# A change to a kernel

A Trainium2 kernel in raw Bass. Each change is traced through the code before it is run; then its result is given, and at the end why.

## The inputs

From the reference program:

~~~python
kernel_name = 'mk_flamingo_gated_d2_seqx_r8_4b876e'
~~~

The reference program's inputs, by name, type and shape:

~~~text
x: float32 [16, 128, 128]
ctx_1024: float32 [16, 77, 128]
g_xattn: float32 [2]
g_ffn: float32 [2]
L0_xattn_W: float32 [128, 128]
L0_xattn_b: float32 [128]
L0_ffn_input_ids: int32 [2, 64]
L0_ffn_gate_w: float32 [16, 128]
L0_ffn_gate_b: float32 [16]
L0_ffn_w13: float32 [16, 128, 128]
L0_ffn_w2: float32 [16, 128, 64]
L0_ffn_w13_s: float32 [128, 128]
L0_ffn_w2_s: float32 [128, 64]
L1_xattn_Wq: float32 [128, 128]
L1_xattn_bq: float32 [128]
L1_xattn_Wk: float32 [128, 128]
L1_xattn_bk: float32 [128]
L1_xattn_Wv: float32 [128, 128]
L1_xattn_bv: float32 [128]
L1_xattn_Wo: float32 [128, 128]
L1_xattn_bo: float32 [128]
L1_ffn_router_w: float32 [8, 128]
L1_ffn_up_proj: float32 [8, 128, 256]
L1_ffn_down_proj: float32 [8, 128, 128]
~~~

## The kernel

This version passes the check below. Parts that the changes do not touch are left out, as marked.

~~~python
from contextlib import ExitStack
import concourse.bass as bass
from concourse import mybir
F32 = mybir.dt.float32
F32R = mybir.dt.float32r
ALU = mybir.AluOpType
ACT = mybir.ActivationFunctionType
AX = mybir.AxisListType.X
P = 128
NB = 16
S = 77
GB = 4
NG = NB // GB
GT = GB * P
GS = GB * S
NH, HD = 16, 8
HG = 4
NHG = NH // HG
HK = NH * S
NU = 2
UH = NH // NU
UK = UH * S
UD = UH * HD
CU = -(-UK // P)
NC = NU * CU
VW = 3 * HD
EPS = 1e-5
START = 1
LOW = -1e30
GONE = -3e30
SUB_EXP = (0, 3)
BIAS_EXP = (1, 2)
QSCALE = float(HD) ** -0.5
def chunk_rows(c):
    return min(P, UK - c % CU * P)
def chunk_col(c):
    return c // CU * UK + c % CU * P
def chunk_head(c):
    return c % CU * P // S
def value_pieces():
    out = []
    for h in range(NH):
        k = 0
        while k < S:
            at = h % UH * S + k
            n = min(S - k, P - at % P)
            out.append((h, h // UH * CU + at // P, at % P, k, n))
            k += n
    return out
class Moe:
    def __init__(self, name, phase, experts, topk, units, shared, scale, x_base, lo_base, route_base):
        self.name, self.phase, self.E, self.K = name, phase, experts, topk
        self.units, self.shared, self.scale = units, shared, scale
        self.W = experts + 8 - topk
        self.x_base, self.lo_base, self.route_base = x_base, lo_base, route_base
def flamingo(nc, x, ctx, g_xattn, g_ffn, w0, b0, gate_w, gate_b, w13, w2, w13_s, w2_s,
             wq, bq, wk, bk, wv, bv, wo, bo, router_w, up, down, ident, vs_seed, out):
    with ExitStack() as stack:
        at = [16512]
        def sb(name, shape, dt=F32, offset=None):
            size = 4
            for n in shape[1:]:
                size *= n
            if offset is None:
                offset = at[0]
                at[0] += -(-size // 32) * 32
            place[name] = offset
            return nc.alloc_sbuf_tensor_at(name, shape, dt, offset=offset)
        place = {}
        def psum(name, shape=(P, 512)):
            return stack.enter_context(nc.psum_tensor(name, list(shape), F32))
        def sem(name):
            return stack.enter_context(nc.semaphore(name))
        X = sb("X", [P, NB * P])
        xh = sb("xh", [P, 2 * GT], F32R)
        xl = sb("xl", [P, 2 * GT], F32R)
        xf = sb("xf", [P, GT], F32, place["xl"])
        KS = sb("KS", [P, NB * HK], F32R)
        wraw = sb("wraw", [P, 4, P], F32, place["KS"])
        w13raw = sb("w13raw", [P, 17 * P], F32, place["KS"] + 16 * P)
        w2raw = sb("w2raw", [P, NB * 64 + 128], F32, place["KS"] + 16 * P + 4 * 17 * P)
        VS = sb("VS", [P, NB, NC * VW])
        WBH = sb("WBH", [P, 17 * P], F32R)
        WBL = sb("WBL", [P, 17 * P], F32R)
        UPH = sb("UPH", [P, 8 * 2 * P], F32R, place["WBH"])
        UPL = sb("UPL", [P, 8 * 2 * P], F32R, place["WBL"])
        W2T = sb("W2T", [P, 9, P])
        sg = sb("sg", [P, 2, GT])
        hb = sb("hb", [P, 2, GT])
        hs = sb("hs", [64, GT])
        PX = sb("PX", [P, 2, HK], F32, place["sg"])
        kr = sb("kr", [P, NHG, NB * S])
        QS = sb("QS", [P, NHG * GT], F32R, place["kr"])
        VX = sb("VX", [P, 2 * NC * P + 320], F32, place["kr"] + 4 * NHG * GT)
        CN = sb("CN", [P, NB, P])
        upraw = sb("upraw", [P, 8 * 2 * P], F32, place["CN"])
        cT = sb("cT", [P, NB * S])
        downw = sb("downw", [P, 8, P], F32, place["cT"])
        MT = sb("MT", [P, NB * S + 48])
        pt = sb("pt", [P, NC * P], F32, place["MT"])
        Vn = sb("Vn", [P, NB, P])
        bctx = sb("bctx", [1, NB * S])
        ct = sb("ct", [P, GT], F32R, place["bctx"])
        selB = sb("selB", [P, 16, 64], F32R, place["Vn"])
        selD = sb("selD", [16, 8], F32R)
        RK = sb("RK", [P, NHG, 6, 32], F32R)
        RQ = sb("RQ", [P, NHG, 5, 32], F32R, None)
        I = sb("I", [P, P])
        xn = sb("xn", [P, GT])
        WX = sb("WX", [P, 3, P])
        WQH = sb("WQH", [P, P], F32R)
        WQL = sb("WQL", [P, P], F32R)
        W0 = sb("W0", [P, P])
        graw = sb("graw", [24, P])
        GWH = sb("GWH", [P, 24], F32R)
        GWL = sb("GWL", [P, 24], F32R)
        kf = sb("kf", [P, GS], F32, place["sg"])
        kh = sb("kh", [P, GS], F32R, place["sg"] + 1 * 1280)
        kl = sb("kl", [P, GS], F32R, place["sg"] + 2 * 1280)
        PA = sb("PA", [P, GS], F32, place["sg"] + 3 * 1280)
        ptA = sb("ptA", [S, GT], F32, place["sg"] + 4 * 1280)
        qf = sb("qf", [P, GT], F32, place["W2T"])
        qh = sb("qh", [P, GT], F32R, place["W2T"] + 4 * GT)
        qf0 = sb("qf0", [P, GT], F32, place["MT"])
        qh0 = sb("qh0", [P, GT], F32R, place["MT"] + 4 * GT)
        sumT = sb("sumT", [P, P], F32, place["Vn"])
        recT = sb("recT", [P, P], F32, place["Vn"] + 4 * P)
        OTs = sb("OTs", [P, P], F32, place["Vn"] + 8 * P)
        bvr = sb("bvr", [P, P])
        tgbo = sb("tgbo", [P, P])
# ... lines 131 to 142 left out
        cmx = sb("cmx", [P, NHG, HG])
        lgT = sb("lgT", [16, GT], F32, place["bctx"] + 4 * GT)
        ql = sb("ql", [P, GT], F32R, place["lgT"])
        lgt = sb("lgt", [P, GB, 16])
        score = sb("score", [P, GB, 16])
        valsB = sb("valsB", [P, GB, 20])
        valsD = sb("valsD", [P, GB, 14])
        repB = sb("repB", [P, GB, 20])
        repD = sb("repD", [P, GB, 14])
        top = sb("top", [P, GB, 8])
        keepB = sb("keepB", [P, GB, 8])
        keepD = sb("keepD", [P, GB, 8])
        rsm = sb("rsm", [P, 2, GB])
        comb = sb("comb", [P, GB, 16])
        CH = sb("CH", [P, GB, 32], F32R)
        assert at[0] <= 229344, at[0]
        bank = [psum(f"bank{i}") for i in range(5)]
        Ybank = psum("Ybank", (P, 2 * 512))
        Tb = psum("Tb")
        bC = [Ybank[:, 0:GT], Ybank[:, GT:2 * GT], bank[4], Tb]
        bOut = [bank[3], Ybank[:, GT:2 * GT]]
        bR0 = [Ybank[:, 0:GT], Tb[:]]
        bVn = [Ybank[:, 0:GT], Ybank[:, GT:2 * GT], bank[3], bank[4]]
        Gb, Ub, Cb = bank[0:2], bank[2:4], bank[4]
        in_id, in_ctx, in_x0, in_x, in_small, in_w, in_w0, in_b0, in_gw, in_col = map(sem, (
            "in_id", "in_ctx", "in_x0", "in_x", "in_small", "in_w", "in_w0", "in_b0", "in_gw", "in_col"))
        gw_hi, sel_rdy = sem("gw_hi"), sem("sel_rdy")
        in_w13, in_w2, in_up, in_seed, in_vs = map(sem, ("in_w13", "in_w2", "in_up", "in_seed", "in_vs"))
        built = sem("built")
        d_set = sem("d_set")
        tg_rdy = sem("tg_rdy")
        su_mm, su_a, su_d = map(sem, ("su_mm", "su_a", "su_d"))
        stats, aggr, var_rdy, rstd_rdy, xn_rdy, xnT, xh_rdy, xl_rdy, x_done = map(sem, (
            "stats", "aggr", "var_rdy", "rstd_rdy", "xn_rdy", "xnT", "xh_rdy", "xl_rdy", "x_done"))
        a_sc, a_max, a_exp, a_ptr, a_ptc, a_sum, a_rec, a_r, a_pv = map(sem, (
            "a_sc", "a_max", "a_exp", "a_ptr", "a_ptc", "a_sum", "a_rec", "a_r", "a_pv"))
        v_mm, v_done, k_mm, k_f, k_h, k_l, rk_mm, kr_done, ks_done = map(sem, (
            "v_mm", "v_done", "k_mm", "k_f", "k_h", "k_l", "rk_mm", "kr_done", "ks_done"))
        route = {n: sem("route_" + n) for n in (
            "mm", "act", "lgT", "exp", "mx", "sub", "score", "vals", "top", "keep", "rep", "msk", "w", "sum", "rec",
            "comb", "hi", "lo", "tr", "rdy")}
        q_mm, q_f, q_h, q_l, qs_mm, qs_done, bo_add = map(sem, (
            "q_mm", "q_f", "q_h", "q_l", "qs_mm", "qs_done", "bo_add"))
        c_sc, c_mx, c_sub, c_exp, c_tr, c_ev, c_pv, c_sum, c_rs, c_norm, c_wo, c_fin = map(sem, (
            "c_sc", "c_mx", "c_sub", "c_exp", "c_tr", "c_ev", "c_pv", "c_sum", "c_rs", "c_norm", "c_wo", "c_fin"))
        vs_zero, vx_rdy, wo_rdy = sem("vs_zero"), sem("vx_rdy"), sem("wo_rdy")
        sh_up, sh_silu, sh_hid = map(sem, ("sh_up", "sh_silu", "sh_hid"))
        up_split, centred = sem("up_split"), sem("centred")
        stored = sem("stored")
        mB = Moe("B", 1, 16, 4, 8, 1, 2.5, 4, 0, 0)
        mD = Moe("D", 3, 8, 2, 8, 0, 1.0, 8, 8, 4)
        for m in (mB, mD):
            m.g_done, m.u_done = sem(m.name + "_gate"), sem(m.name + "_up")
            m.c_done, m.dn = sem(m.name + "_spread"), sem(m.name + "_down")
            m.s_done, m.t2 = sem(m.name + "_silu"), sem(m.name + "_gated")
            m.h_done = sem(m.name + "_hidden")
        mB.wh, mB.wl, mB.wd, mB.sel, mB.vals, mB.rep, mB.keep = WBH, WBL, W2T, selB, valsB, repB, keepB
        mD.wh, mD.wl, mD.wd, mD.sel, mD.vals, mD.rep, mD.keep = UPH, UPL, downw, selD, valsD, repD, keepD
        mB.gcol, mB.ucol = (lambda k: k * P), (lambda k: (8 + k) * P)
        mD.gcol, mD.ucol = (lambda k: 2 * k * P), (lambda k: (2 * k + 1) * P)
        mB.gw, mD.gw = 0, 16
        mB.crow, mD.crow = 96, 0
        mB.spread = lambda k: selB[96:P, 2 * k:2 * k + 2, :].rearrange("p e i -> p (e i)")
        mD.spread = lambda k: selD[:, k:k + 1].to_broadcast([16, P])
        mB.tg, mD.tg = 2, 3
        passed = {e: sem(f"passed_{n}") for e, n in (
            (nc.vector, "dve"), (nc.tensor, "pe"), (nc.gpsimd, "pool"))}
        def wait_apart(eng, semaphore, value):
            eng.wait_ge(semaphore, value)
            eng.sem_inc(passed[eng], 1)
        def slot(g):
            return (g % 2) * GT
        def used(g, k):
            return not (isinstance(g, int) and g == 0 and k < 2)
        pieces = value_pieces()
        block = stack.enter_context(nc.Block())
        @block.sync
        def _(sp):
            def load_x(g, signal):
                sp.dma_start(X[:, g * GT:(g + 1) * GT].rearrange("p (b d) -> p b d", b=GB),
                             x[g * GB:(g + 1) * GB].rearrange("b t d -> t b d")).then_inc(signal, 16)
# ... lines 224 to 244 left out
            sp.wait_ge(v_done, NG)
            for h, c, row, key, n in pieces:
                col = c * VW + (h % UH - chunk_head(c)) * HD
                sp.dma_start(VS[row:row + n, :, col:col + HD],
                             Vn[key:key + n, :, h * HD:(h + 1) * HD]).then_inc(in_vs, 16)
            sp.wait_ge(a_pv, START + NG)
            sp.wait_ge(rk_mm, START + NG * NHG)
# ... lines 252 to 256 left out
                sp.dma_start(VX[:, n * NC * P:(n + 1) * NC * P], vs_seed).then_inc(in_seed, 16)
            for g in range(NG):
                sp.wait_ge(x_done, START + mD.x_base + g + 1)
                sp.dma_start(out[g * GB:(g + 1) * GB].rearrange("b t d -> t b d"),
                             X[:, g * GT:(g + 1) * GT].rearrange("p (b d) -> p b d", b=GB)).then_inc(stored, 16)
            sp.wait_ge(stored, 16 * NG)
        @block.gpsimd
        def _(pool):
            nc.gpsimd.memset(mhalf[:], -0.5)
            nc.gpsimd.memset(valsB[:], LOW)
            nc.gpsimd.memset(valsD[:], LOW)
            nc.gpsimd.memset(keepB[:], LOW)
            nc.gpsimd.memset(keepD[:], LOW)
            nc.gpsimd.memset(RK[:].bitcast(F32), 0.0)
            nc.gpsimd.memset(RQ[:].bitcast(F32), 0.0)
            nc.gpsimd.memset(ones[:], 1.0).then_inc(built, 1)
            pool.dma_start(graw[0:16, :], gate_w).then_inc(in_gw, 16)
            pool.dma_start(graw[16:24, :], router_w).then_inc(in_gw, 16)
            pool.dma_start(cols[:, 0:1], b0.unsqueeze(1)).then_inc(in_b0, 16)
            for dst, src in ((tg[:, 0:2], g_xattn), (tg[:, 2:4], g_ffn)):
                pool.dma_start(dst, src.partition_broadcast(P)).then_inc(in_small, 16)
            def inv_std(n):
                pool.wait_ge(var_rdy, n)
                nc.gpsimd.tensor_tensor(rstd[:], ve[:], mhalf[:], ALU.pow).then_inc(rstd_rdy, 1)
            def spread_keys(g, split_terms):
                for s in split_terms:
                    keys = kr[:, s, bass.ds(g * GS, GS)].rearrange("p (b k) -> p b k", b=GB)
                    dst = KS[:, bass.ds(g * (GB * HK), GB * HK)].rearrange(
                        "p (b s h k) -> p b s h k", b=GB, s=NHG, h=HG)[:, :, s]
                    for h in range(HG):
                        nc.gpsimd.tensor_tensor(dst[:, :, h], keys,
                                                mask4[:, h:h + 1].unsqueeze(2).to_broadcast([P, GB, S]),
                                                ALU.mult).then_inc(ks_done, 1)
            pool.wait_ge(built, 1)
            inv_std(1)
            for dst, src in ((bvr[:], bv), (tgbo[:], bo), (gbr[:], gate_b)):
                pool.dma_start(dst, src.partition_broadcast(P)).then_inc(in_small, 16)
            nc.gpsimd.memset(VS[:], 0.0).then_inc(vs_zero, 1)
            with pool.Fori(1, NG - 1) as g:
                inv_std(g + 1)
# ... lines 297 to 313 left out
            def split_up(n):
                part = bass.ds(n * 512, 512)
                nc.gpsimd.tensor_copy(UPH[:, part], upraw[:, part]).then_inc(up_split, 1)
                wait_apart(pool, up_split, 2 * n + 1)
                nc.gpsimd.tensor_tensor(UPL[:, part], upraw[:, part], UPH[:, part].bitcast(F32),
                                        ALU.subtract).then_inc(up_split, 1)
            def add_bo(g):
                wait_apart(pool, xn_rdy, 2 * NG + g + 1)
                xg = X[:, bass.ds(g * GT, GT)].rearrange("p (b d) -> p b d", b=GB)
                nc.gpsimd.tensor_tensor(xg, xg, tgbo[:].unsqueeze(1).to_broadcast([P, GB, P]),
                                        ALU.add).then_inc(bo_add, 1)
            def norm_apply(n, g):
                wait_apart(pool, xnT, n - 1)
                rows = [xn[:].rearrange("p (b d) -> p b d", b=GB),
                        X[:, bass.ds(g * GT, GT)].rearrange("p (b d) -> p b d", b=GB)]
                nc.gpsimd.tensor_tensor(rows[0], rows[1], mv[:, :, 0:1].to_broadcast([P, GB, P]),
                                        ALU.subtract).then_inc(centred, 1)
                wait_apart(pool, centred, n - 2 * NG - 1)
                nc.gpsimd.tensor_tensor(rows[0], rows[0], rstd[:].unsqueeze(2).to_broadcast([P, GB, P]),
                                        ALU.mult).then_inc(xn_rdy, 1)
# ... lines 334 to 348 left out
            def c_body(g, last):
                for t in range(GB):
                    if not (last and t == GB - 1):
                        place_values(GB * g + t + 1, (t + 1) % 2)
                    if t == 0:
                        add_bo(g)
                    if t == 1:
                        split_up(g)
                    if t == GB - 1 and not last:
                        inv_std(2 * NG + 3 + g)
                        norm_apply(2 * NG + 3 + g, (g + 2) % NG)
            pool.wait_ge(in_seed, 32)
            pool.wait_ge(in_vs, 16 * len(pieces))
            place_values(0, 0, first=True)
            inv_std(2 * NG + 2)
            norm_apply(2 * NG + 2, 1)
            pool.wait_ge(mB.dn, START + NG * mB.units)
            pool.wait_ge(in_up, 32)
            with pool.Fori(0, NG - 1) as g:
# ... lines 368 to 372 left out
        def _(pe):
# ... lines 374 to 390 left out
            for g in range(NG):
                pe.wait_ge(su_a, g + 1)
                mm(bank[g][:, 0:GS], W0[:], cT[:, g * GS:(g + 1) * GS], start=True, stop=True).then_inc(su_mm, 1)
            pe.wait_ge(in_b0, 16)
            for g in range(NG):
# ... lines 396 to 411 left out
            def norm_T(n):
                pe.wait_ge(xn_rdy, n)
                for t in range(GB):
                    i = tr(Tb[:, t * P:(t + 1) * P], xn[:, t * P:(t + 1) * P], I[:])
                i.then_inc(xnT, 1)
# ... lines 417 to 434 left out
            def a_scores(g):
                pe.wait_ge(xh_rdy, g + 1)
                mm(Ybank[:, bass.ds(slot(g), GS)], ones[0:1, :], bctx[0:1, bass.ds(g * GS, GS)], start=True, stop=False,
                   skip_group_check=True)
                for t in range(GB):
                    i = mm(Ybank[:, bass.ds(slot(g) + t * S, S)], xf[:, t * P:(t + 1) * P],
                           MT[:, bass.ds(g * GS + t * S, S)], start=False, stop=t == GB - 1, skip_group_check=True)
                i.then_inc(a_sc, 1)
            def a_keys(g):
                mm(bK[:, 0:GS], WX[:, 0, :], cT[:, bass.ds(g * GS, GS)], start=True, stop=True).then_inc(k_mm, 1)
            def a_repeat(g, terms):
                if terms[0] == 0:
                    pe.wait_ge(k_l, g + 1)
                for s in terms:
                    pe.wait_ge(kr_done, START + NHG * g + max(0, s - 1))
                    mm(bV[s % 2][:, 0:GS], RK[:, s, 2:6, :].rearrange("p a b -> p (a b)"), kh[:], start=True, stop=False)
                    mm(bV[s % 2][:, 0:GS], RK[:, s, 0:4, :].rearrange("p a b -> p (a b)"), kl[:],
                       start=False, stop=True).then_inc(rk_mm, 1)
            def a_probs_T(g):
                pe.wait_ge(a_exp, g + 1)
                pe.wait_ge(a_ptc, START + g)
                for t in range(GB):
                    i = tr(bT[0:S, t * P:(t + 1) * P], PA[:, t * S:(t + 1) * S], I[:])
                i.then_inc(a_ptr, 1)
            def a_mix(g):
                pe.wait_ge(a_ptc, START + g + 1)
                pe.wait_ge(x_done, START + g)
                for t in range(GB):
                    i = mm(bO[:, t * P:(t + 1) * P], ptA[:, t * P:(t + 1) * P],
                           CN[0:S, bass.ds(g * GB + t, 1), :].rearrange("p a d -> p (a d)"), start=True, stop=True)
                i.then_inc(a_pv, 1)
# ... lines 466 to 472 left out
            def a_body(g, scores, norm):
                if scores:
                    a_scores(g + 1)
                a_mix(g)
                if norm:
                    norm_T(g + 3)
                a_repeat(g, (0, 1))
                a_probs_T(g + 1)
                a_keys(g + 1)
                a_repeat(g, (2, 3))
            def split3(dst, w, col, xs, inc):
                for n, (wp, xp) in enumerate(((w[0], xh), (w[0], xl), (w[1], xh))):
                    i = mm(dst, wp[:, col:col + P], xp[:, bass.ds(xs, GT)], start=n == 0, stop=n == 2)
                i.then_inc(inc, 1)
            def m_gate(m, g, k):
                split3(Gb[k % 2][:], (m.wh, m.wl), m.gcol(k), slot(g), m.g_done)
            def m_linear(m, g, k):
                split3(Ub[k % 2][:], (m.wh, m.wl), m.ucol(k), slot(g), m.u_done)
            def m_up(m, g, k, ring=True):
                if ring:
                    pe.wait_ge(m.t2, m.units * g + k - 1)
                if k == 0:
                    pe.wait_ge(xl_rdy, m.lo_base + g + 1)
                m_gate(m, g, k)
                m_linear(m, g, k)
            def m_spread(m, g, k):
                pe.wait_ge(m.h_done, START + m.units * g + k)
                if k == 0:
                    pe.wait_ge(route["rdy"], m.route_base + g + 1)
                mm(Cb[:], m.spread(k), ct[m.crow:m.crow + 2 * m.E, :], start=True, stop=True).then_inc(m.c_done, 1)
            def m_down(m, g, k):
                if k == m.units:
                    wait_apart(pe, sh_hid, g + 1)
                else:
                    wait_apart(pe, m.h_done, START + m.units * g + k + 1)
                if k == 0:
                    pe.wait_ge(x_done, START + m.x_base + g - 1)
                rows = slice(0, 64) if k == m.units else slice(0, P)
                for t in range(GB):
                    lhs = hs[rows, t * P:(t + 1) * P] if k == m.units else hb[:, k % 2, t * P:(t + 1) * P]
                    i = mm(Ybank[:, bass.ds(slot(g) + t * P, P)], lhs, m.wd[rows, k, :],
                           start=(k == 0 and t == 0), stop=k == m.units - 1, skip_group_check=True)
                if k < m.units:
                    i.then_inc(m.dn, 1)
            def m_logits(m, g):
                pe.wait_ge(xl_rdy, m.lo_base + g + 1)
                for n, (wp, xp) in enumerate(((GWH, xh), (GWH, xl), (GWL, xh))):
                    i = mm(Tb[0:m.E, :], wp[:, m.gw:m.gw + m.E], xp[:, bass.ds(slot(g), GT)], start=n == 0, stop=n == 2)
                i.then_inc(route["mm"], 1)
            def m_logits_T(m, g):
                wait_apart(pe, route["act"], m.route_base + g + 1)
                for t in range(GB):
                    i = tr(Tb[:, t * m.E:(t + 1) * m.E], lgT[0:m.E, t * P:(t + 1) * P], I[0:m.E, 0:m.E])
                i.then_inc(route["lgT"], 1)
            def m_route_T(m, g):
                pe.wait_ge(route["lo"], m.route_base + g + 1)
                for t in range(GB):
                    i = tr(Tb[0:2 * m.E, t * P:(t + 1) * P], CH[:, t, 0:2 * m.E].bitcast(F32), I[:])
                i.then_inc(route["tr"], 1)
            def m_body(m, g, nxt, then=None):
                more = nxt is not None and nxt[1] is m
                m_spread(m, g, 0)
                route_next = nxt is not None and nxt[1] is not None
                for k in range(m.units):
                    if k == m.units - 1 and route_next:
                        m_route_T(nxt[1], nxt[2])
                    if k + 2 < m.units:
                        m_up(m, g, k + 2)
                    elif more:
                        m_up(m, g + 1, k + 2 - m.units)
                    if k == 0 and m.shared:
                        split3(Tb[:], (m.wh, m.wl), 2 * m.units * P, slot(g), sh_up)
                    if k + 1 < m.units:
                        m_spread(m, g, k + 1)
                    if k == 4 and route_next:
                        m_logits_T(nxt[1], nxt[2])
                    m_down(m, g, k)
                    if k == 1 and m.shared:
                        m_down(m, g, m.units)
                    if k == 1 and nxt is not None:
                        norm_T(nxt[0])
                    if k == 3 and route_next:
                        m_logits(nxt[1], nxt[2])
                    if then:
                        then(k)
            a_probs_T(0)
            a_keys(0)
            with pe.Fori(0, NG - 2) as g:
                a_body(g, True, True)
            pe.wait_ge(sel_rdy, 1)
            a_body(NG - 2, True, True)
            m_logits(mB, 0)
            a_mix(NG - 1)
            m_logits_T(mB, 0)
            a_repeat(NG - 1, range(NHG))
            m = mB
            pe.wait_ge(kr_done, START + NG * NHG)
            m_up(m, 0, 0, ring=False)
            m_route_T(m, 0)
            m_up(m, 0, 1, ring=False)
            pe.wait_ge(x_done, START + NG)
            m_body(m, 0, (NG + 2, m, 1))
            with pe.Fori(1, NG - 1) as g:
                m_body(m, g, (NG + g + 2, m, g + 1))
            bS3 = [bank[0], bank[1], bank[2], bank[0]]
            bP = [bank[4], Ybank[:, 0:GT], bank[4]]
            def c_query(g):
                pe.wait_ge(xl_rdy, NG + g + 1)
                for n, (wp, xp) in enumerate(((WQH, xh), (WQH, xl), (WQL, xh))):
                    i = mm(Tb[:], wp[:], xp[:, bass.ds(slot(g), GT)], start=n == 0, stop=n == 2)
                i.then_inc(q_mm, 1)
            def c_repeat(g, s):
                if s == 0:
                    pe.wait_ge(q_l, g + 1)
                pe.wait_ge(qs_done, NHG * g + s)
                mm(Tb[:], RQ[:, s, 1:5, :].rearrange("p a b -> p (a b)"), qh[:], start=True, stop=False)
                mm(Tb[:], RQ[:, s, 0:4, :].rearrange("p a b -> p (a b)"), ql[:],
                   start=False, stop=True).then_inc(qs_mm, 1)
            def c_repeat_first(s):
                if s == 0:
                    pe.wait_ge(q_l, 1)
                if s >= 2:
                    pe.wait_ge(qs_done, s - 1)
                mm(bR0[s % 2], RQ[:, s, 1:5, :].rearrange("p a b -> p (a b)"), qh0[:], start=True, stop=False)
                mm(bR0[s % 2], RQ[:, s, 0:4, :].rearrange("p a b -> p (a b)"), ql[:],
                   start=False, stop=True).then_inc(qs_mm, 1)
            def c_scores(g, t, s, first=False):
# ... lines 600 to 602 left out
                if s == 0:
                    pe.wait_ge(c_sub, len(SUB_EXP) * n)
                if s == 1 and not (t == 0 and first):
                    pe.wait_ge(c_exp, NHG * n - 1)
                if s == 3:
                    pe.wait_ge(c_sub, len(SUB_EXP) * n + 1)
                q = QS[:, s * GT + t * P:s * GT + (t + 1) * P]
                mm(bS3[s][:, 0:HG * S], q, KS[:, bass.ds(n * HK + s * HG * S, HG * S)],
                   start=True, stop=True).then_inc(c_sc, 1)
            need = [2, 4, 4]
            def c_transpose(g, t, r):
                n = GB * g + t
                pe.wait_ge(c_exp, NHG * n + need[r])
                pe.wait_ge(c_ev, START + 3 * n + (1 if r == 2 else 0))
                for c in range(4 * r, min(NC, 4 * r + 4)):
                    w = chunk_rows(c)
                    i = tr(bP[r][0:w, c % 4 * P:c % 4 * P + P], PX[:, t % 2, chunk_col(c):chunk_col(c) + w], I[:])
                i.then_inc(c_tr, 1)
# ... lines 621 to 636 left out
            def c_project(g, t):
                n = GB * g + t
                pe.wait_ge(c_norm, START + n + 1)
                mm(bOut[t % 2][:, 2 * P:3 * P], OTs[:], WX[:, 2, :], start=True, stop=True).then_inc(c_wo, 1)
            def c_body(g, first, last):
                for t in range(GB):
# ... lines 643 to 683 left out
            def c_ahead(k):
# ... lines 685 to 692 left out
                if k == mB.units - 1:
                    pe.wait_ge(ks_done, NG * NHG * HG)
                    pe.wait_ge(mB.h_done, START + mB.units * (NG - 1) + mB.units)
                    for s in range(3):
                        c_scores(0, 0, s, first=True)
# ... lines 698 to 714 left out
        def _(act):
            A = nc.scalar.activation
# ... lines 717 to 745 left out
            def norm_hi(n, dst):
                act.wait_ge(xnT, n)
                A(dst, Tb[:], ACT.Copy).then_inc(xh_rdy, 1)
            norm_hi(2, xf[:])
            def a_exps(g):
                act.wait_ge(a_max, g + 1)
                act.wait_ge(a_ptr, START + g)
                for t in range(GB):
                    i = A(PA[:, t * S:(t + 1) * S], Ybank[:, bass.ds(slot(g) + t * S, S)], ACT.Exp,
                          bias=amax[:, t:t + 1])
                i.then_inc(a_exp, 1)
            def a_probs(g):
                act.wait_ge(a_ptr, START + g + 1)
                act.wait_ge(a_pv, START + g)
                A(ptA[:], bank[1][0:S, :], ACT.Copy).then_inc(a_ptc, 1)
            def a_body(g, nxt, more):
                act.wait_ge(k_mm, g + 1)
                A(kf[:], bank[2][:, 0:GS], ACT.Identity, bias=cols[:, 2:3]).then_inc(k_f, 1)
                act.wait_ge(k_f, g + 1)
                act.wait_ge(rk_mm, START + NHG * g)
                A(kh[:], kf[:], ACT.Copy).then_inc(k_h, 1)
                if more:
                    a_exps(g + 1)
                else:
                    m_route_act(mB, 0)
                for s in range(NHG):
                    act.wait_ge(rk_mm, START + NHG * g + s + 1)
                    A(kr[:, s, bass.ds(g * GS, GS)], bank[3 * (s % 2)][:, 0:GS], ACT.Copy).then_inc(kr_done, 1)
                    if s == 0 and nxt is not None:
                        norm_hi(g + 3, nxt)
                    if s == 1 and more:
                        a_probs(g + 1)
            def m_silu(m, g, k):
                act.wait_ge(m.g_done, m.units * g + k + 1)
                if used(g, k):
                    act.wait_ge(m.h_done, START + m.units * g + k - 1)
                A(sg[:, k % 2, :], Gb[k % 2][:], ACT.Silu).then_inc(m.s_done, 1)
            def m_route_act(m, g):
                act.wait_ge(route["mm"], m.route_base + g + 1)
                if m is mB:
                    A(lgT[0:m.E, :], Tb[0:m.E, :], ACT.Tanh, scale=0.5).then_inc(route["act"], 1)
                else:
                    A(lgT[0:m.E, :], Tb[0:m.E, :], ACT.Copy).then_inc(route["act"], 1)
            def m_route_exp(m, g):
                if m is mD:
                    act.wait_ge(route["sub"], g + 1)
                    A(score[:, :, 0:8], lgt[:, :, 0:8], ACT.Exp).then_inc(route["exp"], 1)
            def m_route_copy(m, g):
                act.wait_ge(route["tr"], m.route_base + g + 1)
                A(ct[m.crow:m.crow + 2 * m.E, :], Tb[0:2 * m.E, :], ACT.Copy).then_inc(route["rdy"], 1)
            def m_body(m, g, nxt, then=None, begun=0):
                for k in range(m.units):
                    if k >= begun:
                        m_silu(m, g, k)
                    if then:
                        then(k)
                    if nxt is not None and k == 2:
                        norm_hi(nxt[0], xh[:, bass.ds(slot(nxt[2]), GT)])
                    if nxt is not None and nxt[1] is not None and k == 4:
                        m_route_act(nxt[1], nxt[2])
                    if nxt is not None and nxt[1] is not None and k == 5:
                        m_route_exp(nxt[1], nxt[2])
                    if nxt is not None and nxt[1] is not None and k == m.units - 1:
                        m_route_copy(nxt[1], nxt[2])
                    if k == 1 and m.shared:
                        act.wait_ge(sh_up, g + 1)
                        if used(g, 0):
                            act.wait_ge(m.dn, START + m.units * (g - 1) + 3)
                        A(hs[:], Tb[64:P, :], ACT.Silu).then_inc(sh_silu, 1)
# ... lines 815 to 827 left out
            def c_query(g, to=qf):
                act.wait_ge(q_mm, g + 1)
                if to is qf:
                    act.wait_ge(q_l, g)
                A(to[:], Tb[:], ACT.Identity, bias=cols[:, 1:2], scale=QSCALE).then_inc(q_f, 1)
            def c_repeat(g, s, src=Tb):
                act.wait_ge(qs_mm, NHG * g + s + 1)
                A(QS[:, s * GT:(s + 1) * GT], src[:], ACT.Copy).then_inc(qs_done, 1)
            bSa = [bank[0], bank[1], bank[2], bank[0]]
            def c_exps(g, t, s, first=False):
# ... lines 838 to 846 left out
                else:
                    act.wait_ge(c_sub, len(SUB_EXP) * n + SUB_EXP.index(s) + 1)
                    i = A(p, p, ACT.Exp)
                i.then_inc(c_exp, 1)
            bPa = [bank[4], Ybank[:, 0:GT], bank[4]]
            def c_copy(g, t, r):
                n = GB * g + t
                act.wait_ge(c_tr, START + 3 * n + r + 1)
                act.wait_ge(c_pv, START + n)
                w = min(NC, 4 * r + 4) * P - 4 * r * P
                A(pt[:, 4 * r * P:4 * r * P + w], bPa[r][:, 0:w], ACT.Copy).then_inc(c_ev, 1)
            def c_sums(g, t):
                n = GB * g + t
                act.wait_ge(c_pv, START + n + 1)
                act.wait_ge(c_rs, START + n)
                A(sumT[0:UD, :], bOut[t % 2][UD:P, 0:P], ACT.Copy)
                A(sumT[UD:P, :], bOut[t % 2][0:UD, P:2 * P], ACT.Copy).then_inc(c_sum, 1)
# ... lines 864 to 885 left out
            def c_ahead(k):
                if k == 4:
                    c_query(0, qf0)
                if k == 6:
                    act.wait_ge(ks_done, NG * NHG * HG)
                    c_repeat(0, 0, bR0[0])
                    c_repeat(0, 1, bR0[1])
                if k == 7:
                    c_repeat(0, 2, bR0[0])
                    c_repeat(0, 3, bR0[1])
# ... lines 896 to 912 left out
        def _(dve):
            V = nc.vector
            for s in (x_done, mB.h_done, mD.h_done, c_norm, c_fin, c_rs):
                dve.sem_inc(s, START)
            dve.wait_ge(in_id, 16)
# ... lines 918 to 923 left out
            V.tensor_reduce(mask4[:], I[:].rearrange("p (t h d) -> p h t d", t=4, h=HG), mybir.AxisListType.XY,
                            ALU.add).then_inc(d_set, 1)
            def xt(g, t):
                return X[:, bass.ds(g * GT + t * P, P)]
            def norm_stats(n, g):
                for t in range(GB):
                    i = V.bn_stats(st[:, t, :], xt(g, t))
                i.then_inc(stats, 1)
                wait_apart(dve, stats, n)
                for t in range(GB):
                    i = V.bn_aggr(mv[:, t, :], st[:, t, :])
                i.then_inc(aggr, 1)
                dve.wait_ge(aggr, n)
                V.tensor_scalar(ve[:], mv[:, :, 1], EPS, None, ALU.add).then_inc(var_rdy, 1)
            def norm_apply(n, g, first=False):
                dve.wait_ge(rstd_rdy, n)
                if not first:
                    dve.wait_ge(xnT, n - 1)
                for t in range(GB):
                    i = V.tensor_scalar(xn[:, t * P:(t + 1) * P], xt(g, t), mv[:, t, 0:1], rstd[:, t:t + 1],
                                        ALU.subtract, ALU.mult)
                i.then_inc(xn_rdy, 1)
            def norm_lo(n, g):
                dve.wait_ge(xh_rdy, n)
                V.tensor_tensor(xl[:, bass.ds(slot(g), GT)], Tb[:], xh[:, bass.ds(slot(g), GT)].bitcast(F32),
                                ALU.subtract).then_inc(xl_rdy, 1)
            dve.wait_ge(in_x0, 16)
            norm_stats(1, 0)
            norm_apply(1, 0, first=True)
            V.tensor_tensor(selD[:], I[0:16, 0:8], I[0:16, 8:16], ALU.add)
            V.tensor_tensor(selB[96:P], I[96:P, 96:112].unsqueeze(2).to_broadcast([32, 16, 64]),
                            I[96:P, 112:P].unsqueeze(2).to_broadcast([32, 16, 64]), ALU.add).then_inc(sel_rdy, 1)
            dve.wait_ge(su_a, 6)
            V.tensor_tensor(WQL[:], bank[4][:, 0:P], WQH[:].bitcast(F32), ALU.subtract).then_inc(su_d, 1)
            dve.wait_ge(su_mm, 6)
            V.tensor_copy(GWH[:], Tb[:, 0:24]).then_inc(gw_hi, 1)
            dve.wait_ge(gw_hi, 1)
            V.tensor_tensor(GWL[:], Tb[:, 0:24], GWH[:].bitcast(F32), ALU.subtract).then_inc(su_d, 1)
            for g in range(NG):
                dve.wait_ge(su_mm, 11 + g)
                V.tensor_copy(bctx[0:1, g * GS:(g + 1) * GS], bC[g][0:1, 0:GS]).then_inc(su_d, 1)
            for n in range(5):
                dve.wait_ge(su_a, 11 + n)
                w = (min(17, 4 * n + 4) - 4 * n) * P
                c = 4 * n * P
# ... lines 969 to 971 left out
            def values(g):
                dve.wait_ge(v_mm, g + 1)
                V.tensor_tensor(Vn[0:S, g * GB:(g + 1) * GB, :], bVn[g][0:S, :].rearrange("p (b d) -> p b d", b=GB),
                                bvr[0:S, :].unsqueeze(1).to_broadcast([S, GB, P]), ALU.add).then_inc(v_done, 1)
            norm_stats(2, 1)
            dve.wait_ge(in_small, 16 * 5)
# ... lines 978 to 980 left out
            def a_maxima(g):
                dve.wait_ge(a_sc, g + 1)
                sc = Ybank[:, bass.ds(slot(g), GS)].rearrange("p (t k) -> p t k", t=GB)
                V.tensor_reduce(amax[:], sc, AX, ALU.max, negate=True).then_inc(a_max, 1)
            def a_body(g, nxt, more, stats_of=None):
                dve.wait_ge(a_exp, g + 1)
                V.reduce_sum(asum[:, 0, :], PA[:].rearrange("p (t k) -> p t k", t=GB), AX).then_inc(a_sum, 1)
                if more and nxt is not None:
                    norm_apply(g + 3, nxt)
                    a_maxima(g + 1)
                dve.wait_ge(k_h, g + 1)
                V.tensor_tensor(kl[:], kf[:], kh[:].bitcast(F32), ALU.subtract).then_inc(k_l, 1)
                dve.wait_ge(a_sum, g + 1)
                V.reciprocal(asum[:, 1, :], asum[:, 0, :]).then_inc(a_rec, 1)
                if stats_of is not None:
                    norm_stats(g + 4, stats_of)
                dve.wait_ge(a_rec, g + 1)
                V.tensor_scalar(asum[:, 2, :], asum[:, 1, :], tg[:, 0:1], None, ALU.mult).then_inc(a_r, 1)
                if not more:
                    route_vals(mB, 0)
                    route_pick(mB, 0)
                    route_weights(mB, 0)
                dve.wait_ge(a_r, g + 1)
                dve.wait_ge(a_pv, START + g + 1)
                for t in range(GB):
                    i = V.scalar_tensor_tensor(out=xt(g, t), in0=bank[4][:, t * P:(t + 1) * P],
                                               scalar=asum[:, 2, t:t + 1], in1=xt(g, t), op0=ALU.mult, op1=ALU.add)
                i.then_inc(x_done, 1)
            def route_vals(m, g):
                n = m.route_base + g + 1
                if m is mB:
                    dve.wait_ge(route["lgT"], n)
                    V.tensor_scalar(score[:], Tb[:, 0:GB * 16].rearrange("p (t e) -> p t e", t=GB), 0.5, 0.5, ALU.mult, ALU.add).then_inc(route["score"], 1)
                    dve.wait_ge(route["score"], n)
                    V.tensor_tensor(m.vals[:, :, 0:m.E], score[:], gbr[:].unsqueeze(1).to_broadcast([P, GB, 16]),
                                    ALU.add).then_inc(route["vals"], 1)
                else:
                    dve.wait_ge(route["exp"], g + 1)
                    V.tensor_copy(m.vals[:, :, 0:m.E], score[:, :, 0:8]).then_inc(route["vals"], 1)
            def route_sub(g):
                dve.wait_ge(route["lgT"], mD.route_base + g + 1)
                lg = Tb[:, 0:GB * 8].rearrange("p (t e) -> p t e", t=GB)
                V.reduce_max(rsm[:, 0, :], lg, AX).then_inc(route["mx"], 1)
                dve.wait_ge(route["mx"], g + 1)
                V.tensor_tensor(lgt[:, :, 0:8], lg, rsm[:, 0, :].unsqueeze(2).to_broadcast([P, GB, 8]),
                                ALU.subtract).then_inc(route["sub"], 1)
            def route_pick(m, g):
                n = m.route_base + g + 1
                wait_apart(dve, route["vals"], n)
                for t in range(GB):
                    i = V.max(top[:, t, :], m.vals[:, t, :])
                i.then_inc(route["top"], 1)
                dve.wait_ge(route["top"], n)
                V.tensor_copy(m.keep[:, :, 0:m.K], top[:, :, 0:m.K]).then_inc(route["keep"], 1)
                wait_apart(dve, route["keep"], n)
                for t in range(GB):
                    i = V.match_replace(m.rep[:, t, :], m.keep[:, t, :], m.vals[:, t, :], GONE)
                i.then_inc(route["rep"], 1)
            def route_weights(m, g):
                n = m.route_base + g + 1
                E = m.E
# ... lines 1042 to 1058 left out
            def m_hidden(m, g, k):
                dve.wait_ge(m.s_done, m.units * g + k + 1)
                dve.wait_ge(m.u_done, m.units * g + k + 1)
                V.tensor_tensor(sg[:, k % 2, :], sg[:, k % 2, :], Ub[k % 2][:], ALU.mult).then_inc(m.t2, 1)
                dve.wait_ge(m.t2, m.units * g + k + 1)
                dve.wait_ge(m.c_done, m.units * g + k + 1)
                if used(g, k):
                    dve.wait_ge(m.dn, START + m.units * g + k - 1)
                V.tensor_tensor(hb[:, k % 2, :], sg[:, k % 2, :], Cb[:], ALU.mult).then_inc(m.h_done, 1)
            def m_update(m, g):
                dve.wait_ge(m.dn, START + m.units * (g + 1))
                for t in range(GB):
                    i = V.scalar_tensor_tensor(out=xt(g, t), in0=Ybank[:, bass.ds(slot(g) + t * P, P)],
                                               scalar=tg[:, m.tg:m.tg + 1], in1=xt(g, t), op0=ALU.mult, op1=ALU.add)
                i.then_inc(x_done, 1)
            def m_body(m, g, nxt, then=None):
                for k in range(m.units):
                    m_hidden(m, g, k)
                    if then:
                        then(k)
                    if k == 1 and m.shared:
                        dve.wait_ge(sh_silu, g + 1)
                        V.tensor_tensor(hs[:], hs[:], Tb[0:64, :], ALU.mult).then_inc(sh_hid, 1)
                    if k == 3 and used(g, 0):
                        m_update(m, g - 1)
                    if nxt is None:
                        continue
                    n, nm, ng = nxt
                    if k == 0:
                        norm_stats(n, ng)
                    if k == 1:
                        norm_apply(n, ng)
                    if k == 2:
                        norm_lo(n, ng)
                    if nm is mD and k == 4:
                        route_sub(ng)
                    if nm is not None and k == 4 + (nm is mD):
                        route_vals(nm, ng)
                    if nm is not None and k == 5:
                        route_pick(nm, ng)
                    if nm is not None and k == 6:
                        route_weights(nm, ng)
                if then:
                    then(m.units)
            a_maxima(0)
            values(2)
            values(3)
            dve.wait_ge(tg_rdy, 1)
            V.tensor_scalar(WX[:, 2, :], WX[:, 2, :], tg[:, 1:2], None, ALU.mult).then_inc(wo_rdy, 1)
            V.tensor_scalar(tgbo[:], tgbo[:], tg[:, 1:2], None, ALU.mult).then_inc(d_set, 1)
            norm_stats(3, 2)
            with dve.Fori(0, NG - 3) as g:
                a_body(g, g + 2, True, g + 3)
            dve.wait_ge(x_done, START + 1)
            a_body(NG - 3, NG - 1, True, 0)
            a_body(NG - 2, 0, True)
            norm_lo(NG + 1, 0)
            a_body(NG - 1, None, False)
            m = mB
            m_body(m, 0, (NG + 2, m, 1))
            with dve.Fori(1, NG - 1) as g:
                m_body(m, g, (NG + g + 2, m, g + 1))
            def c_split_high(g, whole=qf, high=qh):
                dve.wait_ge(q_f, g + 1)
                dve.wait_ge(qs_mm, NHG * g)
                V.tensor_copy(high[:], whole[:]).then_inc(q_h, 1)
            def c_split_low(g, whole=qf, high=qh):
                dve.wait_ge(q_h, g + 1)
                V.tensor_tensor(ql[:], whole[:], high[:].bitcast(F32), ALU.subtract).then_inc(q_l, 1)
            bSd = [bank[0], bank[1], bank[2], bank[0]]
            def c_max(g, t, s):
                n = GB * g + t
                dve.wait_ge(c_sc, NHG * n + s + 1)
                V.tensor_reduce(cmx[:, s, :], bSd[s][:, 0:HG * S].rearrange("p (h k) -> p h k", h=HG), AX, ALU.max,
                                negate=True).then_inc(c_mx, 1)
            def c_center(g, t, s, first=False):
                n = GB * g + t
                dve.wait_ge(c_mx, NHG * n + s + 1)
                if not first:
                    dve.wait_ge(c_tr, START + 3 * n - 3)
                V.tensor_tensor(PX[:, t % 2, s * HG * S:(s + 1) * HG * S].rearrange("p (h k) -> p h k", h=HG),
                                bSd[s][:, 0:HG * S].rearrange("p (h k) -> p h k", h=HG),
                                cmx[:, s, :].unsqueeze(2).to_broadcast([P, HG, S]), ALU.add).then_inc(c_sub, 1)
            def c_reciprocal(g, t):
                n = GB * g + t
                dve.wait_ge(c_sum, n + 1)
                V.reciprocal(recT[:], sumT[:]).then_inc(c_rs, 1)
            def c_normalize(g, t):
                n = GB * g + t
                dve.wait_ge(c_rs, START + n + 1)
                dve.wait_ge(c_wo, START + n)
                V.tensor_tensor(OTs[0:UD, :], bOut[t % 2][0:UD, 0:P], recT[0:UD, :], ALU.mult)
                V.tensor_tensor(OTs[UD:P, :], bOut[t % 2][UD:P, P:2 * P], recT[UD:P, :],
                                ALU.mult).then_inc(c_norm, 1)
            def c_final(g, t):
                n = GB * g + t
                if t == 0:
                    dve.wait_ge(bo_add, g + 1)
                dve.wait_ge(c_wo, START + n + 1)
                V.tensor_tensor(xt(g, t), bOut[t % 2][:, 2 * P:3 * P], xt(g, t), ALU.add).then_inc(c_fin, 1)
            def c_body(g, first, last):
                for t in range(GB):
# ... lines 1161 to 1194 left out
            def c_ahead(k):
                if k == 4:
                    c_split_high(0, qf0, qh0)
                    c_split_low(0, qf0, qh0)
                if k == mB.units:
                    for s in range(3):
                        c_max(0, 0, s)
                        if s in SUB_EXP:
                            c_center(0, 0, s, first=True)
# ... lines 1204 to 1221 left out
_INS = ['x', 'ctx_1024', 'g_xattn', 'g_ffn', 'L0_xattn_W', 'L0_xattn_b', 'L0_ffn_gate_w', 'L0_ffn_gate_b',
# ... lines 1223 to 1225 left out
def kernel(**inputs):
# ... lines 1227 to 1237 left out
    for name in _INS + list(consts):
        a = _np.ascontiguousarray(consts[name] if name in consts else inputs[name])
        arrays[f"in_{name}"] = a
        args.append(nc.dram_tensor(f"in_{name}", a.shape, _mybir.dt.from_np(a.dtype), kind="ExternalInput").ap())
    args.append(nc.dram_tensor("out_x", (NB, P, P), _mybir.dt.float32, kind="ExternalOutput").ap())
# ... lines 1243 to 1246 left out
~~~

## The check

Each version is built for the chip and then run in the instruction-level simulator with its race detector on. The run must end, and the outputs must be finite and agree with the reference within bounds. A version can fail by a data race, a semaphore race, a deadlock, NaN or inf, wrong values, a read of memory that it has not written, or a refusal by the build. The simulator fills memory that was never written with NaN and refuses most reads of bytes that still belong to an earlier tile. The race detector takes semaphore waits and drains, with what follows from them, as order. Queue order serves between TensorE's matmuls and transposes, except in the row-tile case below; on another engine it does not order a compute instruction's write after an earlier compute instruction's read, whatever the distance. It also counts as data races, when nothing orders them, two engines on one PSUM bank and 32-partition quadrant, reads included; two matmuls from different row tiles of one tiling mode into one bank and quadrant; and two Pool instructions in which different Q7 cores both read or both write the same 16 partitions, the cores being counted from each operand's start partition. A wait on an engine's compute instruction covers its earlier compute instructions. Most reads of SBUF or PSUM bytes last written under another tensor's name are refused, padding included.

## Change 1, to the kernel above

~~~diff
--- before.py
+++ after.py
@@ -102,7 +102,7 @@
         bctx = sb("bctx", [1, NB * S])
         ct = sb("ct", [P, GT], F32R, place["bctx"])
         selB = sb("selB", [P, 16, 64], F32R, place["Vn"])
-        selD = sb("selD", [16, 8], F32R)
+        selD = sb("selD", [P, 8], F32R)
         RK = sb("RK", [P, NHG, 6, 32], F32R)
         RQ = sb("RQ", [P, NHG, 5, 32], F32R, None)
         I = sb("I", [P, P])
@@ -166,7 +166,7 @@
         Gb, Ub, Cb = bank[0:2], bank[2:4], bank[4]
         in_id, in_ctx, in_x0, in_x, in_small, in_w, in_w0, in_b0, in_gw, in_col = map(sem, (
             "in_id", "in_ctx", "in_x0", "in_x", "in_small", "in_w", "in_w0", "in_b0", "in_gw", "in_col"))
-        gw_hi, sel_rdy = sem("gw_hi"), sem("sel_rdy")
+        gw_hi, sel_rdy, sel_zero = sem("gw_hi"), sem("sel_rdy"), sem("sel_zero")
         in_w13, in_w2, in_up, in_seed, in_vs = map(sem, ("in_w13", "in_w2", "in_up", "in_seed", "in_vs"))
         built = sem("built")
         d_set = sem("d_set")
@@ -202,8 +202,8 @@
         mD.gcol, mD.ucol = (lambda k: 2 * k * P), (lambda k: (2 * k + 1) * P)
         mB.gw, mD.gw = 0, 16
         mB.crow, mD.crow = 96, 0
-        mB.spread = lambda k: selB[96:P, 2 * k:2 * k + 2, :].rearrange("p e i -> p (e i)")
-        mD.spread = lambda k: selD[:, k:k + 1].to_broadcast([16, P])
+        mB.spread = lambda k: selB[:, 2 * k:2 * k + 2, :].rearrange("p e i -> p (e i)")
+        mD.spread = lambda k: selD[:, k:k + 1].to_broadcast([P, P])
         mB.tg, mD.tg = 2, 3
         passed = {e: sem(f"passed_{n}") for e, n in (
             (nc.vector, "dve"), (nc.tensor, "pe"), (nc.gpsimd, "pool"))}
@@ -269,6 +269,8 @@
             nc.gpsimd.memset(keepD[:], LOW)
             nc.gpsimd.memset(RK[:].bitcast(F32), 0.0)
             nc.gpsimd.memset(RQ[:].bitcast(F32), 0.0)
+            nc.gpsimd.memset(ct[:].bitcast(F32), 0.0)
+            nc.gpsimd.memset(selD[:].bitcast(F32), 0.0)
             nc.gpsimd.memset(ones[:], 1.0).then_inc(built, 1)
             pool.dma_start(graw[0:16, :], gate_w).then_inc(in_gw, 16)
             pool.dma_start(graw[16:24, :], router_w).then_inc(in_gw, 16)
@@ -499,7 +501,7 @@
                 pe.wait_ge(m.h_done, START + m.units * g + k)
                 if k == 0:
                     pe.wait_ge(route["rdy"], m.route_base + g + 1)
-                mm(Cb[:], m.spread(k), ct[m.crow:m.crow + 2 * m.E, :], start=True, stop=True).then_inc(m.c_done, 1)
+                mm(Cb[:], m.spread(k), ct[:], start=True, stop=True).then_inc(m.c_done, 1)
             def m_down(m, g, k):
                 if k == m.units:
                     wait_apart(pe, sh_hid, g + 1)
@@ -571,6 +573,7 @@
             m_route_T(m, 0)
             m_up(m, 0, 1, ring=False)
             pe.wait_ge(x_done, START + NG)
+            pe.wait_ge(sel_zero, 1)
             m_body(m, 0, (NG + 2, m, 1))
             with pe.Fori(1, NG - 1) as g:
                 m_body(m, g, (NG + g + 2, m, g + 1))
@@ -950,7 +953,7 @@
             dve.wait_ge(in_x0, 16)
             norm_stats(1, 0)
             norm_apply(1, 0, first=True)
-            V.tensor_tensor(selD[:], I[0:16, 0:8], I[0:16, 8:16], ALU.add)
+            V.tensor_tensor(selD[0:16, :], I[0:16, 0:8], I[0:16, 8:16], ALU.add)
             V.tensor_tensor(selB[96:P], I[96:P, 96:112].unsqueeze(2).to_broadcast([32, 16, 64]),
                             I[96:P, 112:P].unsqueeze(2).to_broadcast([32, 16, 64]), ALU.add).then_inc(sel_rdy, 1)
             dve.wait_ge(su_a, 6)
@@ -1114,6 +1117,8 @@
             a_body(NG - 2, 0, True)
             norm_lo(NG + 1, 0)
             a_body(NG - 1, None, False)
+            dve.wait_ge(in_vs, 16 * len(pieces))
+            V.memset(selB[0:96].rearrange("p e i -> p (e i)").bitcast(F32), 0.0).then_inc(sel_zero, 1)
             m = mB
             m_body(m, 0, (NG + 2, m, 1))
             with dve.Fori(1, NG - 1) as g:
~~~

### Trace

1. The hunks in order.
 - `selD` goes from `[16, 8]` to `[P, 8]`, F32R.
 - A semaphore `sel_zero` is added.
 - `mB.spread` now takes all 128 partitions of `selB`, and `mD.spread` all 128 of `selD`.
 - Pool gains two memsets, over `ct` and `selD`, before the `ones` memset that increments `built`.
 - `m_spread` streams `ct[:]` in place of `ct[m.crow:m.crow + 2 * m.E, :]` into `Cb` (bank 4).
 - PE waits `sel_zero` at 1 before the first B body.
 - DVE writes `selD[0:16, :]` instead of `selD[:]`.
 - DVE waits `in_vs` and clears `selB[0:96]`, incrementing `sel_zero`.

2. Space. The allocator advances by free bytes only: 8 * 4 = 32 bytes for `selD` before and after. No offset moves. `ct` and `selB` are overlays at explicit offsets, so the total is unchanged.

3. Operand legality. The stationary operand for B is `selB[:, 2k:2k+2, :]`, giving [128, 128]. For D it is [128, 1] broadcast to [128, 128]. The moving operand is [128, 512], and the output is `Cb[:]`, 128 x 512 fp32, which is 2 KiB and one bank. K is 128 on both sides and both start at partition 0. The Pool memsets write through `.bitcast(F32)`, the form that `RK` and `RQ` use. The `selB` memset flattens [96, 16, 64] to [96, 1024] starting at partition 0. None of these shapes offers a ground for refusal.

4. Is the Pool memset of `selD` ordered before the DVE write of `selD[0:16, :]`? DVE runs `norm_apply(1, 0, first=True)` first, which has `dve.wait_ge(rstd_rdy, n)` with n = 1. Pool increments `rstd_rdy` in `inv_std(1)`, after `pool.wait_ge(built, 1)`, and `built` comes from the `ones` memset behind both new memsets. The DVE write is therefore later, and PE receives it through `sel_rdy`.

5. Could clearing `selB[0:96]` collide with the DMAs that read `Vn`? `selB` takes 16 * 64 * 4 = 4096 bytes at `place["Vn"]`, the first half of the 8192 bytes of `Vn`. `values(g)` writes partitions 0 to 76, and the piece DMAs read them, each adding 16 to `in_vs`. DVE waits for `16 * len(pieces)`, the full count of all pieces. The Trainium skill's DMA page says that only the full count means that the data has landed, so the reads are over. Rows 96 to 127 were written earlier under `selB`, and `Vn` writes only `[0:S]`.

6. Can that wait hang? SP issues the pieces after `sp.wait_ge(v_done, NG)`, before its waits on `a_pv` and `rk_mm`. DVE issues `values(2)` and `values(3)` before `a_body`. SP lines 224 to 244 are left out and are not guessed at. The printed chain needs nothing from DVE beyond what precedes the new wait. PE waits `sel_zero` right after its wait for the `x_done` count of START + NG, which DVE raises in its own `a_body(NG - 1)`, ahead of the new wait. No cycle shows.

7. Stationary rows in phase B: rows 0 to 95 are zero from the new memset, and 96 to 127 come from `sel_rdy`. Both are under the name `selB`, and PE waits for both before `m_body(m, 0, ...)`. This operand is complete.

8. The moving operand `ct[:]`, with the last writer of each row at the first B spread. `ct` is [P, 512] at `place["bctx"]`, bytes 0 to 2047 of that slot. `bctx` is `[1, NB * S]` = [1, 1232] at the same offset, so it covers bytes 0 to 4927 of partition 0. Partition 0 of `ct` lies wholly inside `bctx[0, 0:512]`.

9. Which write to partition 0 is later? Pool clears `ct` before `built`. DVE then runs, for g in 0..3, `V.tensor_copy(bctx[0:1, g * GS:(g + 1) * GS], bC[g][0:1, 0:GS])` with GS = 308. The g = 0 copy writes elements 0 to 307, and g = 1 writes 308 to 615. These stand after `norm_apply(1, 0, first=True)` in DVE order, whose wait on `rstd_rdy` already covers the Pool memset, as in step 4. So the `bctx` bytes land after the zeros on every schedule, with no race. They must land there, since `a_scores` reads `bctx` for all groups.

10. Does anything rewrite partition 0 under the name `ct` before the first spread? For B, `m_route_copy` writes `A(ct[m.crow:m.crow + 2 * m.E, :], ...)` with crow = 96 and E = 16, rows 96 to 127 only. The new DVE code clears `selB`, not `ct`. `lgT` starts at `place["bctx"] + 4 * GT`, byte 2048, beyond `ct`. The D copy writes rows 0 to 15, but only for phase D, after all of B. ACT lines 815 to 827 are left out; the printed `m_route_copy` is the only `ct` writer named.

11. The first `m_spread(mB, 0, 0)` thus streams partition 0, elements 0 to 511, whose last writer is `bctx`. Numerically the zero row of `selB` would cancel these finite numbers, so values alone would not reveal it. The check, however, refuses most reads of bytes last written under another tensor's name. The old slice `ct[96:128, :]` never touched partition 0.

12. Remaining places. Rows 1 to 95 hold the Pool zeros under `ct`. Group 1's copy into rows 96 to 127 waits `route["tr"]`, and `m_route_T` is issued at k = 7, after the last spread at k = 6, so the wait covers it. In phase D, rows 0 to 15 are rewritten under `ct`, and rows 96 to 127 keep finite B weights against zeros in `selD`. No fault is added there.

13. Weighing. The space, the `selD` order, the `Vn` reads and the `sel_zero` wait close. The partition 0 read in the first B spread is met on every schedule and precedes anything in phases C or D. The forecast is a refused read of bytes that still belong to `bctx`, through the name `ct`.

Verdict before the run: it reads memory that it has not written, or goes out of bounds (chance of passing: 4 in 100).

### Result

The version read memory that it had not written, or went out of bounds.

~~~text
RuntimeError: Attempt to read data for sbuf tensor ct_78 (id: 35) accessed memory that's potentially conflicting with
  - bctx_77 (line 68, 
~~~

## Trying a fix

Steps 8 to 11 found it. The message, cut after "line 68,", names `ct_78` as the reader and `bctx_77` as the conflicting tensor. Partition 0 can be cleared under `ct` after the last `a_scores` and before the first spread, so the too-early Pool clear moves to DVE, beside the `selB` clear.

~~~diff
--- before.py
+++ after.py
@@ -270,5 +270,4 @@
             nc.gpsimd.memset(RK[:].bitcast(F32), 0.0)
             nc.gpsimd.memset(RQ[:].bitcast(F32), 0.0)
-            nc.gpsimd.memset(ct[:].bitcast(F32), 0.0)
             nc.gpsimd.memset(selD[:].bitcast(F32), 0.0)
             nc.gpsimd.memset(ones[:], 1.0).then_inc(built, 1)
@@ -1118,4 +1117,5 @@
             norm_lo(NG + 1, 0)
             a_body(NG - 1, None, False)
+            V.memset(ct[0:96].bitcast(F32), 0.0)
             dve.wait_ge(in_vs, 16 * len(pieces))
             V.memset(selB[0:96].rearrange("p e i -> p (e i)").bitcast(F32), 0.0).then_inc(sel_zero, 1)
~~~

`a_maxima(3)` made DVE wait `a_sc` at 4, so the last printed read of `bctx` is over before the clear. The increment of `sel_zero` follows it on DVE and covers it for PE. ACT fills rows 96 to 127, disjoint from the clear, and `lgT` begins at byte 2048. No space or semaphore count changes. What remains is a left-out reader of `bctx`, or a second fault hidden until now; both look unlikely. Chance of passing: 88 in 100.

The patched version passed the check.

The pass confirms that clearing rows 0 to 95 under `ct` on DVE, covered for PE by `sel_zero`, removes the refused read with no race or deadlock in the simulator; the patched version was not run on a chip. It cures the fault, since row 0 is now last written under `ct`, with zeros. It gives up the early clear on Pool. Only row 0 needed the later clear, and no run tested that smaller form.

## Why change 1 failed

The rule comes from the stated check: most reads of bytes last written under another tensor's name are refused, whatever their values. Before the change the moving operand of phase B was rows 96 to 127 of `ct`, and `bctx` lies in partition 0 only. The refusal does not name the reading instruction; the first B `m_spread` is the likely one. On a chip (not run), row 0 of `selB` is zero, so finite `bctx` values contribute nothing, and phase D rewrites rows 0 to 15 of `ct` first. By the code only the checker objects.

The trace in hindsight. The forecast was right. Step 9 decided it, by placing the `bctx` copies after Pool's zeros, and step 11 applied the naming rule to that row. Step 10 is false where it says "the printed `m_route_copy` is the only `ct` writer named": `nc.gpsimd.memset(ct[:].bitcast(F32), 0.0)` is a second printed writer, used by step 9 itself. It runs earlier, so the finding stands. Steps 6 and 10 touch left-out lines and say so. The result indicates that no unseen line rewrote row 0 under `ct`, and the pass of the patched version in the simulator clears the `sel_zero` wait of deadlock there.

To carry over. When a matmul operand is widened from a partition slice to the whole tensor, check for every added row who wrote it last and under which name, above all where the tensor shares an offset with another whose writes come after the clearing memset.
